# A change to a kernel

A Trainium2 kernel in raw Bass. Each change is traced through the code before it is run; then its result is given, and at the end why.

## The inputs

From the reference program:

~~~python
kernel_name = 'mk_adaln_d2_jaxref_r8_ff32f7'
~~~

The reference program's inputs, by name, type and shape:

~~~text
L0_attn_x: float32 [1, 1024, 512]
L0_attn_Wq: float32 [512, 512]
L0_attn_Wk: float32 [128, 512]
L0_attn_Wv: float32 [128, 512]
L0_attn_Wo: float32 [512, 512]
L0_ffn_gate_w: float32 [512, 8]
L0_ffn_up_w: float32 [512, 1024]
L0_ffn_down_w: float32 [1024, 512]
L0_ffn_fc1_w: float32 [512, 256]
L0_ffn_fc2_w: float32 [256, 512]
L0_ffn_expert_w: float32 [256, 256]
L0_ffn_ln_gamma: float32 [512]
L0_ffn_ln_beta: float32 [512]
L0_c: float32 [1, 512]
L0_wmod: float32 [512, 3072]
L1_attn_w_down: float32 [128, 512]
L1_attn_b_down: float32 [128]
L1_attn_w_up: float32 [512, 128]
L1_attn_b_up: float32 [512]
L1_attn_gate1: float32 []
L1_attn_hy_in_w: float32 [552, 128]
L1_attn_hy_conv_w: float32 [288, 1, 7]
L1_attn_hy_conv_b: float32 [288]
L1_attn_hy_dt_bias: float32 [4]
L1_attn_hy_A_log: float32 [4]
L1_attn_hy_D: float32 [4]
L1_attn_hy_fcD_w: float32 [4, 256]
L1_attn_hy_norm_w: float32 [256]
L1_attn_hy_out_w: float32 [128, 256]
L1_ffn_w1: float32 [1376, 512]
L1_ffn_w3: float32 [1376, 512]
L1_ffn_w2: float32 [512, 1376]
L1_ffn_lora_A1: float32 [16, 512]
L1_ffn_lora_B1: float32 [1376, 16]
L1_ffn_lora_A3: float32 [16, 512]
L1_ffn_lora_B3: float32 [1376, 16]
L1_ffn_lora_A2: float32 [16, 1376]
L1_ffn_lora_B2: float32 [512, 16]
L1_c: float32 [1, 512]
L1_wmod: float32 [512, 3072]
~~~

## The kernel

This version passes the check below. Parts that the changes do not touch are left out, as marked.

~~~python
from contextlib import ExitStack
import concourse.bass as bass
from concourse import mybir
F32 = mybir.dt.float32
F32R = mybir.dt.float32r
BF16 = mybir.dt.bfloat16
ALU = mybir.AluOpType
ACT = mybir.ActivationFunctionType
AXX = mybir.AxisListType.X
P = 128
T = 1024
D = 512
NT = T // P
KC = D // P
HALF = T // 2
NKV, G, DH = 8, 4, 16
# ... lines 17 to 29 left out
HT_W, ACT_W, WR_W = 0, 8192, 8192 + 22528
X_B = SB0 + 4 * AR_WORDS
XN_B = X_B + 16384
RAW_B = XN_B + 8192
FULL_B = RAW_B + 8192
MISC_B = FULL_B + 4096
HT_B = SB0
ACT_B = SB0 + 4 * ACT_W
WR_B = SB0 + 4 * WR_W
# ... lines 39 to 41 left out
        self.at = {}
    def add(self, name):
        assert name not in self.at, name
        self.at[name] = (self.n, 0)
        self.n += 1
# ... lines 47 to 50 left out
    def before(self, name, turn=0):
        base, per = self.at[name]
        return base + turn * per if per else base
class Banks:
    def __init__(self):
        self.count = [0] * 8
        self.at = {}
        self.next = 0
    def add(self, name, bank=None):
        assert name not in self.at, name
        if bank is None:
            bank = self.next
            self.next = (self.next + 1) % 8
        self.at[name] = (bank, self.count[bank], 0)
        self.count[bank] += 1
# ... lines 66 to 79 left out
MIXER = [("mid", 0, 0), ("in", 0, 0), ("ln", 0, 1), ("mid", 0, 1), ("fd", 0, 0), ("in", 0, 1),
         ("out", 0, 0), ("dg", 0, 0), ("scale", 0, 0), ("fd", 0, 1), ("in", 1, 0),
         ("out", 0, 1), ("dg", 0, 1), ("rest", 0, 0), ("scale", 0, 1), ("fd", 1, 0), ("in", 1, 1),
         ("out", 1, 0), ("dg", 1, 0), ("rest", 0, 1), ("scale", 1, 0), ("fd", 1, 1), ("up", 1, 0),
         ("out", 1, 1), ("dg", 1, 1), ("lora", 1, 1), ("scale", 1, 1), ("up", 1, 1)]
# ... lines 85 to 89 left out
MIXER_POOL.insert(MIXER_POOL.index(("up", 1, 0)), ("out", 1, 1))
MIXER_POOL.remove(("ln", 0, 1))
MIXER_POOL.insert(1, ("ln", 0, 1))
W2_PIECES = (HC1 + 1) // 2
W2_AHEAD = 4
def plan():
    banks, pieces, prods = Banks(), Order(), Order()
    banks.add("mod0", bank=0)
    banks.add("mod0T", bank=1)
# ... lines 99 to 109 stand in the diff
    banks.add("modT")
    for hf in range(2):
        for c in range(KC):
            banks.add(("aT", hf, c))
    def turned(L, hf):
        for c in range(KC):
            banks.add(("ln", L, hf, c))
# ... lines 117 to 120 left out
    for hf in range(2):
# ... lines 122 to 128 left out
    for hf in range(2):
# ... lines 130 to 136 left out
    for kind, y, hf in MIXER:
# ... lines 138 to 163 left out
    for hf in range(2):
# ... lines 165 to 172 left out
    banks.loop([x for j in range(2) for x in
                [("lora", "L", j), ("lora3", "L", j), ("h1", "L", j, 0), ("h3", "L", j, 0),
                 ("h1", "L", j, 1), ("h3", "L", j, 1)]], HC1 // 2 - 1)
    for k in range(W2_AHEAD):
        banks.add(("lora2", k))
    for hf in range(2):
# ... lines 179 to 209 left out
    for hf in range(2):
# ... lines 211 to 213 left out
    for hf in range(2):
# ... lines 215 to 283 left out
def adaln_two_blocks(nc, a, out):
    banks, pieces, prods = plan()
    with ExitStack() as ctx:
        cursor = [MISC_B]
        def at(name, shape, dt, offset=None):
            if offset is None:
                offset = cursor[0]
                size = 4 if dt in (F32, F32R) else 2
                for n in shape[1:]:
                    size *= n
                cursor[0] += (size + 31) // 32 * 32
            return nc.alloc_sbuf_tensor_at(name, shape, dt, offset=offset)
        def sem(name):
            return ctx.enter_context(nc.semaphore(name))
        AR = at("arena", [P, AR_WORDS], F32R, SB0)
        def ar(word, *dims):
            n = 1
            for d in dims:
                n *= d
            v = AR[:, word:word + n]
            if len(dims) == 2:
                v = v.rearrange("p (a b) -> p a b", b=dims[1])
            if len(dims) == 3:
                v = v.rearrange("p (a b c) -> p a b c", b=dims[1], c=dims[2])
            return v
        K = 256
        hT = [ar(HT_W, KC, T), ar(HT_W + KC * T, KC, T)]
        x = at("x", [P, NT, D], F32, X_B)
        xnb = at("xnb", [P, 4, D], F32, XN_B)
        raw = at("raw", [P, 2, 1024], F32, RAW_B)
        full = at("full", [P, 2, D], F32, FULL_B)
        Qst = at("Qst", [99, NKV, G, T], BF16, ACT_B)
        Kst = at("Kst", [99, NKV, T], BF16, ACT_B + 65536)
        vtok = at("vtok", [P, NT, P], F32, ACT_B + 81920)
        wkv = at("wkv", [P, KC, 2 * P], F32, ACT_B + 81920)
        vr = at("vr", [P, NT, 32], F32, ACT_B + 81920 + 4096)
# ... lines 320 to 326 stand in the diff
        qraw = [raw[:, 0, :], raw[:, 1, :], at("qraw3", [P, T], F32, XN_B + 4096)[:, :]]
        qsw = [at(f"qsw{k}", [P, T], F32, b)[:, :] for k, b in ((1, WR_B + 32 * 1024), (2, XN_B), (3, HT_B + 28 * 1024))]
        qacc = at("qacc", [P, T], F32, WR_B + 36 * 1024)
        qparts = at("qparts", [P, 3, T], BF16, WR_B + 40 * 1024)
        rq = [at(f"rq{k}", [P, HALF], F32, WR_B + b * 1024) for k, b in enumerate((36, 38, 46))]
        parts = [at(f"parts{k}", [P, 3, HALF], BF16, b)
                 for k, b in enumerate((WR_B + 40 * 1024, WR_B + 43 * 1024, XN_B))]
        wm0 = at("wm0", [P, KC, 1024], F32, ACT_B)
        wmr = at("wmr", [P, KC, MODW], F32, WR_B)
        att = at("att", [P, NT, D], F32, WR_B + 16 * 1024)
        pr = at("pr", [P, PRING, D], F32, HT_B)
        ot = at("ot", [P, 2, D], F32, HT_B + PRING * 2048)
        gabc = at("gabc", [P, D], F32, WR_B + 12 * 1024)
        gtmp = at("gtmp", [P, D], F32, WR_B + 14 * 1024)
        Wo = [ar(WR_W + 32 * K, KC, D), ar(WR_W + 40 * K, KC, D)]
# ... lines 342 to 395 left out
        mod0c = at("mod0c", [P, 8], F32)
# ... lines 397 to 416 left out
        C_C, C_G, C_BD, C_CW, C_CB, C_D, C_NW = 0, 8, 9, 10, 12, 14, 16
        ps = ctx.enter_context(nc.psum_tensor("ps", [P, 8, 512], F32))
# ... lines 419 to 422 left out
        full_b = [sem(f"bank{b}_full") for b in range(8)]
        read_b = [sem(f"bank{b}_read") for b in range(8)]
        raw_in = [sem(f"raw{s}_loaded") for s in range(2)]
        piece_done, piece_scaled = sem("piece_split"), sem("piece_scaled")
        x_in = [sem(f"x_half{h}_loaded") for h in range(2)]
        wm0_in = [sem(f"mod0_weights{kc}_loaded") for kc in range(KC)]
        trig_in = [sem(f"cos_sin{hf}_loaded") for hf in range(2)]
# ... lines 430 to 434 left out
        ln_hi, ln_lo_v, ln_lo_g = sem("ln_hi_ready"), sem("ln_lo_by_vector"), sem("ln_lo_by_gpsimd")
# ... lines 436 to 440 left out
        sw_done = sem("later_queries_swapped")
        kst_ones = sem("key_rows_of_ones_ready")
        q_out, k_rest = sem("later_query_parts_out"), sem("keys_of_later_heads_loaded")
# ... lines 444 to 451 stand in the diff
        modrow_out, wmr_in = sem("mod_piece_stored"), sem("mod_weights_loaded")
        t_full, exp_done, pv_done = sem("scoresT_ready"), sem("exp_done"), sem("pv_done")
        vr_ready, o_copied = sem("v_of_head_ready"), sem("ctx_copied")
# ... lines 455 to 475 left out
        def filled(eng, job, turn=0):
            b, n = banks.get(job, turn)
            eng.wait_ge(full_b[b], n + 1)
            return b
        def evacuated(eng, job, turn=0):
            b, n = banks.get(job, turn)
            eng.wait_ge(read_b[b], n + 1)
        def bank_of(eng, job, turn=0):
            b, n = banks.get(job, turn)
            if not (isinstance(n, int) and n == 0):
                eng.wait_ge(read_b[b], n)
            return b
        def piece_slot(name):
            return pieces.at[name][0] % 2
        def raw_loaded(eng, name, turn=0):
            base, per = pieces.at[name]
            eng.wait_ge(raw_in[base % 2], 16 * (base // 2 + 1) + (8 * per * turn if per else 0))
            return base % 2
        def weights(eng, name, turn=0):
            eng.wait_ge(piece_done, pieces.before(name, turn) + 1)
# ... lines 496 to 503 stand in the diff
            def link(self, ins):
                ins.then_inc(self.s, 1)
                self.n += 1
                if self.turn is None:
                    self.eng.wait_ge(self.s, self.n)
                else:
                    self.eng.wait_ge(self.s, self.turn * self.per + self.n)
            def tick(self, ins):
                ins.then_inc(self.s, 1)
                self.n += 1
            def wait(self):
                self.eng.wait_ge(self.s, self.n)
# ... lines 516 to 527 left out
        def _(sp):
            def load_piece(name, src, cols_, turn=0):
                n = pieces.before(name, turn)
                s = piece_slot(name)
                if not (isinstance(n, int) and n < 2):
                    sp.wait_ge(piece_done, n - 1)
                sp.dma_start(raw[:, s, 0:cols_], src).then_inc(raw_in[s], 16)
            sp.dma_start(cols[:, 0:18], a["cols"]).then_inc(c_in, 16)
            for t in range(4):
                sp.dma_start(x[:, t, :], a["x"][t * P:(t + 1) * P, :]).then_inc(x_in[0], 16)
            for kc in range(KC):
# ... lines 539 to 545 stand in the diff
                load_piece(("wqkv", k), wqkv_in[:, 2 * k:2 * k + 2, 0:D], 1024)
            sp.dma_start(rq[0][:, 0:2 * P], a["mask"]).then_inc(mask_in, 16)
            tok = [slice(0, HALF), slice(HALF, T)]
            for hf in range(2):
                sp.dma_start(cosb[:, tok[hf]], a["cos"][:, tok[hf]]).then_inc(trig_in[hf], 16)
                sp.dma_start(sinb[:, tok[hf]], a["sin"][:, tok[hf]]).then_inc(trig_in[hf], 16)
# ... lines 552 to 602 left out
            sp.wait_ge(modrow_out, 32 * NKV)
# ... lines 604 to 619 left out
            sp.wait_ge(s_read, ctx_at(NKV - 1) + 2)
# ... lines 621 to 668 left out
        def _(pe):
            def mm(outp, lhs, rhs, start, stop):
                return nc.tensor.matmul(outp, lhs, rhs, start=start, stop=stop, skip_group_check=True)
            def mm3(outp, lhs, rhs, start, stop):
                mm(outp, lhs[0], rhs[0], start, False)
                mm(outp, lhs[0], rhs[1], False, False)
                return mm(outp, lhs[1], rhs[0], False, stop)
            def hilo(pair, f):
                return f(pair[0]), f(pair[1])
# ... lines 678 to 690 left out
            for kc in range(KC):
                pe.wait_ge(wm0_in[kc], 16)
                for q in range(4):
                    last = mm(ps[32 * q:32 * q + 32, b, 0:256], sc32[:, kc, :, :].rearrange("p l m -> p (l m)"), wm0[:, kc, 256 * q:256 * q + 256],
                              kc == 0, kc == KC - 1)
            last.then_inc(full_b[b], 1)
            evacuated(pe, "mod0")
            pe.wait_ge(ident_in, 16)
            b = bank_of(pe, "mod0T")
            for k in range(2):
# ... lines 701 to 738 stand in the diff
                w = width(i, kh)
                before = slots_before(h, s)
                if not isinstance(before, int) or before >= 2:
# ... lines 742 to 744 left out
                for e in range(heads):
                    o = ps[:, 2 * slot + e // per, w * (e % per):w * (e % per) + w]
                    last = mm(o, Qst[0:KROWS, bass.ds(h, 1), g0 + e, i * P:(i + 1) * P]
# ... lines 748 to 750 left out
                    if diag:
                        last = mm(o[:, w - P:w], identb[:, :], maskb[:, 0, :], False, True)
# ... lines 753 to 823 left out
            for b in range(4):
                pe.wait_ge(read_b[b], banks.attn[b])
            pe.wait_ge(k_ones, 1)
            pe.wait_ge(kst_ones, 1)
            pe.wait_ge(k_in[0], 96)
# ... lines 829 to 842 stand in the diff
                s_unit(1, s)
            for b in range(4, 8):
                pe.wait_ge(read_b[b], banks.attn[b])
            head_body(0, True, True, False)
            with pe.Fori(0, NKV - 3) as k:
                head_body(k + 1, True, True, True)
            head_body(NKV - 2, True, False, True)
            head_body(NKV - 1, False, False, True)
            pv_round(NKV - 1, ROUNDS - 1)
            ctx_turn(NKV - 1, ctx_at(NKV - 1))
            pe.wait_ge(s_read, ctx_at(NKV - 1) + 2)
# ... lines 854 to 944 left out
            for kind, y, hf in MIXER:
# ... lines 946 to 995 left out
                elif kind == "up":
# ... lines 997 to 1000 left out
                    for t in range(4 * hf, 4 * hf + 4):
                        b = bank_of(pe, ("wup", t))
                        mm3(ps[:, b, :], hilo(hob, lambda h: h[:, tl(t)]), Wuo, True, True).then_inc(full_b[b], 1)
# ... lines 1004 to 1039 left out
            for q in range(1):
                for c in range(HC1):
# ... lines 1042 to 1045 left out
                    weights(pe, ("w2", c // 2))
# ... lines 1047 to 1052 left out
        def _(act):
            A = nc.scalar.activation
            chain = Chain(act, act_c)
            def ln_full(L, hf, c, scale, bias):
                b = filled(act, ("ln", L, hf, c))
# ... lines 1058 to 1066 stand in the diff
            tok = [slice(0, HALF), slice(HALF, T)]
            act.wait_ge(c_in, 16)
            A(sce[:, :], cols[:, 0:9], ACT.Exp, scale=-1.0).then_inc(c_exp, 1)
            act.wait_ge(consts, 2)
            A(Kst[KROWS:KROWS + 3, :, :].rearrange("p n t -> p (n t)"),
# ... lines 1072 to 1091 stand in the diff
                A(qraw[c - 1][:, tok[hf]], ps[:, b, :], ACT.Copy).then_inc(read_b[b], 1)
                evacuated(act, ("q", c, hf))
                nc.scalar.sem_inc(q_raw, 1)
            def part_hi(n):
                act.wait_ge(rope_q, n + 1)
                if n >= 3:
                    act.wait_ge(part_out[n % 3], 16)
                A(parts[n % 3][:, 0, :], rq[n % 3][:, :], ACT.Copy).then_inc(part_h, 1)
            def part_mid(n):
# ... lines 1101 to 1135 stand in the diff
                    act.wait_ge(s_full, ctx_at(n - 1) + 2)
                for b in range(2):
                    A(ot[:, b, :], ps[:, 6 + b, :], ACT.Copy).then_inc(o_copied, 1)
            def head_body(n, first):
                for k in range(NTU):
# ... lines 1141 to 1145 left out
                    A(pr[:, k % PRING, :], ps[:, 4 + k % 2, :], ACT.Exp, scale=float(DH) ** -0.5).then_inc(exp_done, 1)
            head_body(0, True)
            head_body(1, False)
            with act.Fori(0, NKV - 2) as k:
                head_body(k + 2, False)
            copy_ctx(NKV - 1)
# ... lines 1152 to 1155 left out
            for hf in range(2):
# ... lines 1157 to 1159 left out
                A(lg[:, tok[hf]], ps[0:NE, b, :], ACT.Copy).then_inc(read_b[b], 1)
                for m in range(2):
                    split_hi(("fc1", hf, m), lat[0][:, m, tok[hf]])
            def relu_unit(i, j, hf):
# ... lines 1164 to 1166 left out
                A(full[:, s, :], ps[:, b, :], ACT.Relu).then_inc(pr_first, 1)
# ... lines 1168 to 1182 left out
            ln_split(act, 1, 1)
# ... lines 1184 to 1190 left out
            act.wait_ge(s_top, 1)
            for t in range(NT):
                if t == NT - 1:
# ... lines 1194 to 1200 stand in the diff
                A(full[:, t % 2, :], ps[:, b, :], ACT.Copy, scale=s2[:, t:t + 1]).then_inc(read_b[b], 1)
            def w13_hi(piece, slot, job, turn=0):
                evacuated(act, job, turn)
                A(W13[slot][0][:, :, :, :].rearrange("p a c n -> p (a c n)"), raw[:, piece_slot(piece), :], ACT.Copy)\
                    .then_inc(w_hi, 1)
            def squares(y, hf):
                for m in range(2):
                    act.wait_ge(yz_ready, 4 * y + 2 * hf + m + 1)
                    if y == 1:
                        filled(act, ("hout", 0, hf))
                    A(yzr[0][:, m, tok[hf]], yz[:, m, tok[hf]], ACT.Copy).then_inc(yz_hi, 1)
                    A(sq[:, m, tok[hf]], yz[:, m, tok[hf]], ACT.Square).then_inc(sq_ready, 1)
            for kind, y, hf in MIXER:
                if kind == "ln":
                    act.wait_ge(y_var, NT)
                    for c in range(KC):
                        ln_full(2, 1, c, modc[:, 20 + c:21 + c], modc[:, 16 + c:17 + c])
                elif kind == "mid":
                    b = filled(act, ("mid", hf))
                    A(midf[:, tok[hf]], ps[:, b, :], ACT.Gelu, bias=cols[:, C_BD:C_BD + 1]).then_inc(read_b[b], 1)
                elif kind == "in":
                    for m in range(2):
# ... lines 1223 to 1226 left out
                        A(xs[:, m, tok[hf]], ps[:, b, :], ACT.Silu, scale=cols[:, C_CW + m:C_CW + m + 1],
                          bias=cols[:, C_CB + m:C_CB + m + 1]).then_inc(read_b[b], 1)
                        evacuated(act, ("xs", y, hf, m))
                        A(xsr[0][:, m, tok[hf]], xs[:, m, tok[hf]], ACT.Copy).then_inc(xs_hi, 1)
                    for m in range(2):
                        b = filled(act, ("z", y, hf, m))
                        A(sz[:, m, tok[hf]], ps[:, b, :], ACT.Silu).then_inc(read_b[b], 1)
                elif kind == "fd":
                    squares(y, hf)
                elif kind == "scale":
# ... lines 1237 to 1239 left out
                    A(rb[:, :], ps[:, b, :], ACT.Copy).then_inc(read_b[b], 1)
# ... lines 1241 to 1245 left out
            def gate_unit(i, name, c, halves=(0, 1)):
                for hf in halves:
# ... lines 1248 to 1250 left out
                    A(full[:, s, :], ps[:, b, :], ACT.Silu).then_inc(read_b[b], 1)
# ... lines 1252 to 1269 left out
            def w2_hi(c):
                act.wait_ge(w2_scaled, c + 1)
                A(W2[c][0], raw[:, piece_slot(("w2", c // 2)), D * (c % 2):D * (c % 2) + D], ACT.Copy).then_inc(w_hi, 1)
# ... lines 1273 to 1281 left out
        def _(dve):
# ... lines 1283 to 1288 left out
            def ln_finish(L, hf):
                chain.wait()
                for t in range(4):
                    ins = V.bn_aggr(mv[:, hf, t, :], st[:, t, :])
                    if t < 3:
                        chain.tick(ins)
                link(ins)
# ... lines 1296 to 1311 stand in the diff
                        dve.wait_ge(ln_hi, n + 1)
                        V.tensor_tensor(hT[1][:, c, tok[hf]], turned_chunk(c), hT[0][:, c, tok[hf]].bitcast(F32),
                                        ALU.subtract).then_inc(ln_lo_v, 1)
            def split_lo(order_n, job, hi, dst):
                dve.wait_ge(sp_hi, order_n + 1)
                b = banks.get(job)[0]
                V.tensor_tensor(dst, ps[:, b, :], hi.bitcast(F32), ALU.subtract).then_inc(read_b[b], 1)
# ... lines 1319 to 1336 left out
            def first_modulation():
# ... lines 1338 to 1342 left out
                V.tensor_scalar(mod0c[:, 4:8].rearrange("p (q k) -> p q k", k=2), cview[:, 2:4, :], 1.0, None, ALU.add)\
                    .then_inc(read_b[b], 1)
            swap = [p ^ 8 for p in range(32)]
            def rope_begin(n):
                job = ("q", 0, n // 2) if n % 2 else ("k", n // 2)
                b = filled(dve, job)
                V.stream_shuffle(rsw[:, n % 2, :], ps[:, b, :], swap).then_inc(rope_sw, 1)
                if n >= 3:
                    dve.wait_ge(part_l, n - 2)
                V.tensor_tensor(rq[n % 3][:, :], ps[:, b, :], cosb[:, tok[n // 2]], ALU.mult).then_inc(read_b[b], 1)
            def rope_end(n):
                evacuated(dve, ("q", 0, n // 2) if n % 2 else ("k", n // 2))
                dve.wait_ge(rope_sin, n + 1)
                V.tensor_tensor(rq[n % 3][:, :], rq[n % 3][:, :], rsw[:, n % 2, :], ALU.add).then_inc(rope_q, 1)
            def rope_rest(n):
                dve.wait_ge(part_h, n + 1)
                V.tensor_tensor(rq[n % 3][:, :], rq[n % 3][:, :], parts[n % 3][:, 0, :], ALU.subtract).then_inc(part_r, 1)
            for hf in range(2):
# ... lines 1361 to 1363 left out
                ln_finish(0, hf)
                ln_norm(0, hf)
                if hf:
# ... lines 1367 to 1390 stand in the diff
                slot = s % 2
                w = width(i, kh)
                per = min(heads, 512 // w)
# ... lines 1394 to 1397 left out
            def maxima(h):
# ... lines 1399 to 1409 left out
                V.tensor_tensor(mparts[:, 2, :], mt[:, 1, :], mparts[:, 1, :], ALU.subtract).then_inc(mt_parts, 1)
# ... lines 1411 to 1432 left out
            def swap_queries(c):
# ... lines 1434 to 1436 left out
                for half in range(2):
                    V.stream_shuffle(qsw[c - 1][:, tok[half]], qraw[c - 1][:, tok[half]], swap).then_inc(sw_done, 1)
            for s in range(NS):
# ... lines 1440 to 1446 stand in the diff
            maxima(0)
            for s in range(AHEAD):
                s_unit(1, s)
            head_body(0, True, True, False)
            dve.wait_ge(part_q, 3)
            with dve.Fori(0, NKV - 3) as k:
                chain.enter(k, 5)
                head_body(k + 1, True, True, True)
            chain.leave(NKV - 3)
            head_body(NKV - 2, True, False, True)
            dve.wait_ge(ga_in, 16)
            floor_gate(gabc[:, :], gtmp[:, :]).then_inc(ga_ready, 1)
            head_body(NKV - 1, False, False, True)
            ctx_norm(NKV - 1)
            b = filled(dve, "modT")
# ... lines 1462 to 1464 left out
            V.tensor_scalar(modc[:, 32:36], modc[:, 32:36], 1.0, None, ALU.add).then_inc(read_b[b], 1)
# ... lines 1466 to 1470 left out
            def add_x(job, t, other):
                b = filled(dve, job)
                V.tensor_tensor(x[:, t, :], ps[:, b, :], other, ALU.add).then_inc(read_b[b], 1)
# ... lines 1474 to 1496 left out
            for t in range(NT):
                ins = V.max(top[:, t, :], ps[:, b, NE * t:NE * t + NE])
            ins.then_inc(read_b[b], 1)
# ... lines 1500 to 1505 left out
            with dve.Fori(0, HC0 // 2) as i:
                for j in range(2):
                    for hf in range(2):
# ... lines 1509 to 1513 left out
                        V.tensor_tensor(xnb[:, s, :], ps[:, b, :], full[:, s, :], ALU.mult).then_inc(read_b[b], 1)
                        dve.wait_ge(pr_hi, k + 1)
                        c = bass.ds(2 * i + j, 1)
                        V.tensor_tensor(u[1][:, c, tok[hf]].rearrange("p o n -> p (o n)"), xnb[:, s, :],
                                        u[0][:, c, tok[hf]].rearrange("p o n -> p (o n)").bitcast(F32),
                                        ALU.subtract).then_inc(pr_lo, 1)
# ... lines 1520 to 1536 left out
            for t in range(NT + 1):
                if t == NT - 1:
                    ln_hi_(2, 0)
                if t < NT:
# ... lines 1541 to 1545 left out
                    V.tensor_tensor(yb[:, s, :], ps[:, b, :], full[:, s, :], ALU.add).then_inc(read_b[b], 1)
# ... lines 1547 to 1564 left out
            def merge(piece, jobs, turn=0):
                s = raw_loaded(dve, piece, turn)
                for which, job in enumerate(jobs):
                    b = filled(dve, job, turn)
                    r = raw[:, s, 512 * which:512 * which + 512]
                    V.scalar_tensor_tensor(out=r, in0=ps[:, b, :], scalar=2.0, in1=r, op0=ALU.mult, op1=ALU.add)\
                        .then_inc(read_b[b], 1)
            def centred(t):
                V.scalar_tensor_tensor(out=rt[:, t, :], in0=x[:, t, :], scalar=mv[:, t // 4, t % 4, 0:1], in1=Abc[:, :],
                                       op0=ALU.subtract, op1=ALU.mult).then_inc(rn_ready, 1)
# ... lines 1575 to 1578 left out
            def mean_squares(y, hf):
                b = filled(dve, ("ssq", y, hf))
                V.tensor_scalar(hms[:, :], ps[:, b, 0:4], 1.0 / DIN, EPS, ALU.mult, ALU.add).then_inc(read_b[b], 1)
            for kind, y, hf in MIXER:
# ... lines 1583 to 1598 left out
                elif kind == "fd":
                    for m in range(2):
# ... lines 1601 to 1604 left out
                        V.scalar_tensor_tensor(out=yz[:, m, tok[hf]], in0=ps[:, b, :], scalar=cols[:, C_D + m:C_D + m + 1],
                                               in1=xs[:, m, tok[hf]], op0=ALU.add, op1=ALU.mult).then_inc(read_b[b], 1)
# ... lines 1607 to 1610 left out
                    for m in range(2):
                        n = 4 * y + 2 * hf + m
                        dve.wait_ge(yz_hi, n + 1)
                        V.tensor_tensor(yzr[1][:, m, tok[hf]], yz[:, m, tok[hf]], yzr[0][:, m, tok[hf]].bitcast(F32),
                                        ALU.subtract).then_inc(yz_lo, 1)
# ... lines 1616 to 1626 left out
                elif kind == "scale":
# ... lines 1628 to 1630 left out
                    if y == 0:
                        V.tensor_tensor(o, ps[:, b, :], rb[:, :], ALU.mult).then_inc(read_b[b], 1)
                        evacuated(dve, ("hout", y, hf))
                    else:
                        V.scalar_tensor_tensor(out=o, in0=ps[:, b, :], scalar=alf[:, 1:2], in1=rb[:, :], op0=ALU.mult,
                                               op1=ALU.mult).then_inc(read_b[b], 1)
# ... lines 1637 to 1665 left out
            def gate_unit(i, name, c, halves=(0, 1)):
                for hf in halves:
# ... lines 1668 to 1672 left out
                    V.tensor_tensor(xnb[:, s, :], ps[:, b, :], full[:, s, :], ALU.mult).then_inc(read_b[b], 1)
                    dve.wait_ge(pr_hi, k + 1)
                    V.tensor_tensor(gT[1][:, bass.ds(c, 1), tok[hf]].rearrange("p o n -> p (o n)"), xnb[:, s, :],
                                    gT[0][:, bass.ds(c, 1), tok[hf]].rearrange("p o n -> p (o n)").bitcast(F32),
                                    ALU.subtract).then_inc(pr_lo, 1)
# ... lines 1678 to 1689 left out
            def merge2(c):
# ... lines 1691 to 1693 left out
                V.scalar_tensor_tensor(out=r, in0=ps[:, b, :], scalar=2.0, in1=r, op0=ALU.mult, op1=ALU.add)\
                    .then_inc(read_b[b], 1)
# ... lines 1696 to 1706 left out
        def _(pool):
# ... lines 1708 to 1712 left out
            def split(name, n, hi, lo, turn=0, loaded=False, last=True, at=0):
                s = piece_slot(name)
# ... lines 1715 to 1717 left out
                r = raw[:, s, at:at + n]
                link(tscopy(hi, r))
                ins = nc.gpsimd.tensor_tensor(lo, r, hi.bitcast(F32), ALU.subtract)
                if last:
                    ins.then_inc(piece_done, 1)
# ... lines 1723 to 1727 left out
                    nc.gpsimd.reg_add(count, value, 0)
                    pool.wait_ge(consts, 1)
                    pool.wait_ge(sem_, count)
# ... lines 1731 to 1756 stand in the diff
            def part_lo(n):
# ... lines 1758 to 1780 stand in the diff
                    pool.wait_ge(part_out[1], 16)
                else:
                    pool.wait_ge(q_out, 16 * (c - 1))
# ... lines 1784 to 1788 left out
                for k in range(2):
                    link(tscopy(qparts[:, k, :], qacc[:, :]))
                    rest_ = nc.gpsimd.tensor_tensor(qacc[:, :] if k == 0 else qparts[:, 2, :], qacc[:, :], qparts[:, k, :],
                                                    ALU.subtract)
# ... lines 1793 to 1811 left out
            nc.gpsimd.tensor_tensor(lpart[:, 2, :], lraw[:, :], lpart[:, 1, :], ALU.subtract).then_inc(lpart_ready, 1)
# ... lines 1813 to 1815 left out
            for j in range(KC):
                k, half = divmod(j, 2)
# ... lines 1818 to 1826 left out
            pool.wait_ge(s_read, ctx_at(NKV - 1) + 2)
# ... lines 1828 to 1833 left out
            def up_pieces(turn, j):
# ... lines 1835 to 1843 left out
                nc.gpsimd.tensor_tensor(Wd0[1][:, bass.ds(c, 1), :].rearrange("p o n -> p (o n)"),
                                        raw[:, piece_slot(("down", j)), 0:D],
                                        Wd0[0][:, bass.ds(c, 1), :].rearrange("p o n -> p (o n)").bitcast(F32),
                                        ALU.subtract).then_inc(piece_done, 1)
# ... lines 1848 to 1873 left out
            def w13_lo(slot, name, k):
                pool.wait_ge(w_hi, k + 1)
                nc.gpsimd.tensor_tensor(W13[slot][1].rearrange("p a b c -> p (a b c)"), raw[:, piece_slot(name), :],
                                        W13[slot][0].rearrange("p a b c -> p (a b c)").bitcast(F32),
                                        ALU.subtract).then_inc(piece_done, 1)
# ... lines 1879 to 1885 left out
            for kind, y, hf in MIXER_POOL:
                if kind == "ln":
                    ln_lo_(2, 1)
                elif kind == "in":
                    for m in range(2):
                        n = 4 * y + 2 * hf + m
                        pool.wait_ge(xs_hi, n + 1)
                        nc.gpsimd.tensor_tensor(xsr[1][:, m, tok[hf]], xs[:, m, tok[hf]],
                                                xsr[0][:, m, tok[hf]].bitcast(F32), ALU.subtract).then_inc(xs_lo, 1)
# ... lines 1895 to 1918 left out
            for c in range(HC1):
                pool.wait_ge(w_hi, HC1 + c + 1)
                ins = nc.gpsimd.tensor_tensor(W2[c][1], raw[:, piece_slot(("w2", c // 2)), D * (c % 2):D * (c % 2) + D],
                                              W2[c][0].bitcast(F32), ALU.subtract)
                if c % 2 or c == HC1 - 1:
                    ins.then_inc(piece_done, 1)
def _rope(np):
# ... lines 1926 to 1928 left out
    lo, hi = 1024 / 4.0, 1024 / 1.0
# ... lines 1930 to 1937 left out
def _layout(np, i):
# ... lines 1939 to 1944 left out
    wq = g("L0_attn_Wq").T.reshape(D, NKV, G, DH).transpose(0, 2, 1, 3).reshape(D, D)
# ... lines 1946 to 2004 left out
~~~

## The check

Each version is built for the chip and then run in the instruction-level simulator with its race detector on. The run must end, and the outputs must be finite and agree with the reference within bounds. A version can fail by a data race, a semaphore race, a deadlock, NaN or inf, wrong values, a read of memory that it has not written, or a refusal by the build. The simulator fills memory that was never written with NaN and refuses most reads of bytes that still belong to an earlier tile.

## Change 1, to the kernel above

~~~diff
--- before.py
+++ after.py
@@ -99,11 +99,10 @@
     for c in range(KC):
         banks.add(("ln", 0, 0, c), bank=2 + c)
     banks.add(("k", 0), bank=6)
-    banks.add(("v", 0), bank=7)
     for c in range(KC):
         banks.add(("ln", 0, 1, c), bank=c)
-    for name, b in ((("q", 0, 0), 4), (("k", 1), 5), (("q", 0, 1), 6), (("v", 1), 7), (("q", 1, 0), 4),
-                    (("q", 1, 1), 5), (("q", 2, 0), 6), (("q", 2, 1), 7), (("vT", 0), 4), (("vT", 1), 5),
+    for name, b in ((("q", 0, 0), 7), (("k", 1), 4), (("q", 0, 1), 5), (("v", 0), 6), (("q", 1, 0), 7),
+                    (("v", 1), 4), (("q", 1, 1), 5), (("q", 2, 0), 6), (("q", 2, 1), 7), (("vT", 0), 4), (("vT", 1), 5),
                     (("q", 3, 0), 6), (("q", 3, 1), 7)):
         banks.add(name, bank=b)
     banks.attn = list(banks.count)
@@ -320,7 +319,8 @@
         mt = at("mt", [32, 2, P], F32, ACT_B + 81920 + 5120)
         mparts = at("mparts", [32, 3, P], BF16, ACT_B + 81920 + 6144)
         maskb = at("maskb", [P, 2, P], BF16, ACT_B + 81920 + 7168)
-        Wqkv = [ar(WR_W, KC, 768), ar(WR_W + 3072, KC, 768)]
+        h0T = at("h0T", [P, KC, T], F32, HT_B)
+        wq = at("wq", [P, KC, D], F32, WR_B)
         cosb = at("cosb", [P, T], F32, WR_B + 24 * 1024)
         sinb = at("sinb", [P, T], F32, WR_B + 28 * 1024)
         rsw = at("rsw", [P, 2, HALF], F32, WR_B + 32 * 1024)
@@ -444,8 +444,7 @@
         k_in = [sem(f"keys_of_first_heads_loaded{hf}") for hf in range(2)]
         q0_in = [sem(f"queries_of_first_heads_loaded{hf}") for hf in range(2)]
         q_in = [None] + [sem(f"query_stacks{c}_loaded") for c in range(1, NKV // 2)]
-        wq_hi, wq2_in, wq2_done = (sem("qkv_weights_hi_ready"), sem("qkv_weights_2_loaded"),
-                                   sem("qkv_weights_2_split"))
+        wkv_in, wq_sorted = sem("key_value_weights_loaded"), sem("query_weights_sorted")
         k_ones = sem("k_ones_ready")
         s_full, s_read = sem("score_unit_ready"), sem("score_unit_read")
         nm_ready, mt_parts, mrow_in = sem("row_maxima_ready"), sem("max_parts_ready"), sem("max_rows_loaded")
@@ -496,8 +495,8 @@
         def turned_chunk(c):
             return full[:, c, :] if c < 2 else xnb[:, c, :]
         def ln_split(eng, L, hf):
-            eng.wait_ge(ln_lo_v, 2 * (2 * L + hf) + 2)
-            eng.wait_ge(ln_lo_g, 2 * (2 * L + hf) + 2)
+            eng.wait_ge(ln_lo_v, 2 * (2 * L + hf - 2) + 2)
+            eng.wait_ge(ln_lo_g, 2 * (2 * L + hf - 2) + 2)
         class Chain:
             def __init__(self, eng, s):
                 self.eng, self.s, self.n, self.turn = eng, s, 0, None
@@ -539,7 +538,7 @@
                 sp.dma_start(wm0[:, kc, :], a["wm0"][:, 1024 * kc:1024 * (kc + 1)]).then_inc(wm0_in[kc], 16)
             sp.dma_start(ident[:, :], a["ident"]).then_inc(ident_in, 16)
             wqkv_in = a["wqkv"].rearrange("p (c n) -> p c n", c=KC)
-            sp.dma_start(wkv[:, :, :], wqkv_in[:, :, D:D + 2 * P]).then_inc(wq2_in, 16)
+            sp.dma_start(wkv[:, :, :], wqkv_in[:, :, D:D + 2 * P]).then_inc(wkv_in, 16)
             for t in range(4, 8):
                 sp.dma_start(x[:, t, :], a["x"][t * P:(t + 1) * P, :]).then_inc(x_in[1], 16)
             for k in range(2):
@@ -701,38 +700,34 @@
                 last = nc.tensor.transpose(ps[:, b, k * P:(k + 1) * P], full[:, 0, k * P:(k + 1) * P], ident[:, :])
             last.then_inc(full_b[b], 1)
             ln_turn(0, 0)
-            def project(name, hf, cols_):
+            def project(name, hf, w, fresh=False):
                 b = bank_of(pe, name)
                 for kc in range(KC):
-                    last = mm3(ps[:, b, :], hilo(Wqkv, lambda w: cols_(w[:, kc, :])),
-                               hilo(hT, lambda h: h[:, kc, tok[hf]]), kc == 0, kc == KC - 1)
+                    if fresh:
+                        evacuated(pe, ("ln", 0, hf, kc))
+                    last = mm(ps[:, b, :], w[:, kc, :], h0T[:, kc, tok[hf]], kc == 0, kc == KC - 1)
                 last.then_inc(full_b[b], 1)
             def keys(hf):
-                project(("k", hf), hf, lambda w: w[:, D:D + P])
+                project(("k", hf), hf, wkv[:, :, 0:P], True)
             def values(hf):
-                project(("v", hf), hf, lambda w: w[:, D + P:D + 2 * P])
+                project(("v", hf), hf, wkv[:, :, P:2 * P])
             def queries(c, hf):
-                project(("q", c, hf), hf, lambda w: w[:, c * P:(c + 1) * P])
+                project(("q", c, hf), hf, wq[:, :, c * P:(c + 1) * P])
             def values_turn(hf):
                 evacuated(pe, ("v", hf))
                 b = bank_of(pe, ("vT", hf))
                 for t in range(4):
                     last = nc.tensor.transpose(ps[:, b, tl(t)], full[:, hf, tl(t)], ident[:, :])
                 last.then_inc(full_b[b], 1)
-            ln_split(pe, 0, 0)
-            pe.wait_ge(wq2_done, 1)
+            pe.wait_ge(wkv_in, 16)
             keys(0)
             ln_turn(0, 1)
-            values(0)
-            weights(pe, ("wqkv", 1))
+            pe.wait_ge(wq_sorted, KC)
             queries(0, 0)
-            ln_split(pe, 0, 1)
             keys(1)
             queries(0, 1)
-            values(1)
+            values(0)
             queries(1, 0)
-            queries(1, 1)
-            queries(2, 0)
             def s_unit(h, s):
                 slot = s % 2
                 i, g0, heads, kh = SUNITS[s]
@@ -829,14 +824,15 @@
             pe.wait_ge(q0_in[0], 96)
             for s in range(NS):
                 if s == LATER:
-                    queries(2, 1)
+                    values(1)
+                    queries(1, 1)
                     for hf in range(2):
                         values_turn(hf)
                     pe.wait_ge(k_in[1], 96)
                     pe.wait_ge(q0_in[1], 96)
                 s_unit(0, s)
-                if s in (9, 13):
-                    queries(3, (9, 13).index(s))
+                if s in (7, 10, 13, 16):
+                    queries(*divmod((7, 10, 13, 16).index(s) + 4, 2))
             max_turn(0)
             mod_step(0)
             for s in range(AHEAD):
@@ -1058,9 +1054,13 @@
                 half = 2 * L + hf
                 if c >= 2:
                     filled(act, ("ln", L, hf, KC - 1))
-                elif half:
-                    act.wait_ge(ln_lo_v if c % 2 else ln_lo_g, 2 * (half - 1) + 1)
+                elif half > 2:
+                    act.wait_ge(ln_lo_v if c % 2 else ln_lo_g, 2 * (half - 3) + 1)
                 A(turned_chunk(c), ps[:, b, :], ACT.Identity, scale=scale, bias=bias).then_inc(read_b[b], 1)
+            def ln_first(hf, c):
+                b = filled(act, ("ln", 0, hf, c))
+                A(h0T[:, c, tok[hf]], ps[:, b, :], ACT.Identity, scale=mod0c[:, 4 + c:5 + c], bias=mod0c[:, c:c + 1])\
+                    .then_inc(read_b[b], 1)
             def split_hi(job, dst):
                 b = filled(act, job)
                 A(dst, ps[:, b, :], ACT.Copy).then_inc(sp_hi, 1)
@@ -1072,20 +1072,16 @@
               ones[KROWS:KROWS + 3, 0:1].to_broadcast([3, NKV * T]), ACT.Copy).then_inc(kst_ones, 1)
             b = filled(act, "mod0")
             A(full[:, 0, 0:256], ps[:, b, 0:256], ACT.Copy).then_inc(read_b[b], 1)
-            def wkv_hi():
-                act.wait_ge(wq2_in, 16)
-                A(Wqkv[0][:, :, D:D + 2 * P], wkv[:, :, :], ACT.Copy).then_inc(wq_hi, 1)
-            def wq_by_heads(w, kc):
-                return w[:, kc, 0:D].rearrange("p (n g d) -> p g n d", n=NKV, g=G)
-            def wq_hi_(k):
+            def sort_queries(k):
                 s = raw_loaded(act, ("wqkv", k))
                 for c in range(2):
-                    A(wq_by_heads(Wqkv[0], 2 * k + c), raw[:, s, c * D:(c + 1) * D].rearrange("p (g n d) -> p g n d", g=G, n=NKV),
-                      ACT.Copy).then_inc(wq_hi, 1)
+                    ins = A(wq[:, 2 * k + c, :].rearrange("p (n g d) -> p g n d", n=NKV, g=G),
+                            raw[:, s, c * D:(c + 1) * D].rearrange("p (g n d) -> p g n d", g=G, n=NKV),
+                            ACT.Copy).then_inc(wq_sorted, 1)
+                act.wait_ge(wq_sorted, 2 * k + 2)
+                nc.scalar.sem_inc(piece_done, 1)
             def values_out(hf):
                 b = filled(act, ("v", hf))
-                if hf == 0:
-                    ln_split(act, 0, 1)
                 A(full[:, hf, :], ps[:, b, :], ACT.Copy).then_inc(read_b[b], 1)
             def queries_out(c, hf):
                 b = filled(act, ("q", c, hf))
@@ -1101,35 +1097,29 @@
                 act.wait_ge(part_r, n + 1)
                 A(parts[n % 3][:, 1, :], rq[n % 3][:, :], ACT.Copy).then_inc(part_m, 1)
             evacuated(act, "mod0T")
-            for c in range(2):
-                ln_full(0, 0, c, mod0c[:, 4 + c:5 + c], mod0c[:, c:c + 1])
-            wkv_hi()
-            for c in range(2, KC):
-                ln_full(0, 0, c, mod0c[:, 4 + c:5 + c], mod0c[:, c:c + 1])
-            wq_hi_(0)
-            wq_hi_(1)
-            for c in range(2):
-                ln_full(0, 1, c, mod0c[:, 4 + c:5 + c], mod0c[:, c:c + 1])
-            part_hi(0)
-            for c in range(2, KC):
-                ln_full(0, 1, c, mod0c[:, 4 + c:5 + c], mod0c[:, c:c + 1])
+            for c in range(KC):
+                ln_first(0, c)
+            for k in range(2):
+                sort_queries(k)
+            for c in range(KC):
+                ln_first(1, c)
+                if c == 1:
+                    part_hi(0)
             part_mid(0)
-            part_hi(1)
-            part_mid(1)
+            for n in range(1, 4):
+                part_hi(n)
+                part_mid(n)
             values_out(0)
-            part_hi(2)
-            part_mid(2)
-            part_hi(3)
-            part_mid(3)
+            queries_out(1, 0)
             values_out(1)
-            for c, hf in ((1, 0), (1, 1), (2, 0), (2, 1)):
-                queries_out(c, hf)
+            queries_out(1, 1)
             for hf in range(2):
                 b = filled(act, ("vT", hf))
                 A(vtok[:, 4 * hf:4 * hf + 4, :].rearrange("p t n -> p (t n)"), ps[:, b, :], ACT.Copy)\
                     .then_inc(read_b[b], 1)
-            for hf in range(2):
-                queries_out(3, hf)
+            for c in (2, 3):
+                for hf in range(2):
+                    queries_out(c, hf)
             def copy_ctx(n):
                 act.wait_ge(pv_done, n * ROUNDS + ROUNDS)
                 if not (isinstance(n, int) and n == 0):
@@ -1194,7 +1184,7 @@
                     act.wait_ge(y_var, t)
                     for c in range(KC):
                         ln_full(2, 0, c, modc[:, 20 + c:21 + c], modc[:, 16 + c:17 + c])
-                    act.wait_ge(ln_lo_v, 2 * (2 * 2 + 0) + 2)
+                    act.wait_ge(ln_lo_v, 2 * (2 * 2 - 2) + 2)
                 elif t >= 2:
                     act.wait_ge(y_var, t - 1)
                 b = filled(act, ("routed", t))
@@ -1296,16 +1286,16 @@
                 V.tensor_scalar(ve[:, :], mv[:, hf, :, 1], EPS, None, ALU.add).then_inc(ln_var, 1)
             def ln_norm(L, hf):
                 dve.wait_ge(ln_rstd, 2 * L + hf + 1)
-                if 2 * L + hf:
+                if 2 * L + hf > 2:
                     ln_split(dve, *divmod(2 * L + hf - 1, 2))
+                elif 2 * L + hf:
+                    filled(dve, ("ln", 0, 2 * L + hf - 1, KC - 1))
                 for t in range(4):
                     V.tensor_scalar(xnb[:, t, :], x[:, 4 * hf + t, :], mv[:, hf, t, 0:1], rs[:, hf, t:t + 1],
                                     ALU.subtract, ALU.mult).then_inc(ln_xn, 1)
-            def ln_hi_(L, hf, between=None):
+            def ln_hi_(L, hf):
                 for c in range(KC):
-                    n = 8 * L + 4 * hf + c
-                    if c == 2 and between:
-                        between()
+                    n = 8 * (L - 1) + 4 * hf + c
                     evacuated(dve, ("ln", L, hf, c))
                     V.tensor_copy(hT[0][:, c, tok[hf]], turned_chunk(c)).then_inc(ln_hi, 1)
                     if c % 2:
@@ -1367,24 +1357,15 @@
                     break
                 V.memset(vr[:, :, 16:32], 1.0).then_inc(v_ones, 1)
                 first_modulation()
-                ln_hi_(0, 0)
             dve.wait_ge(mask_in, 16)
             link(V.tensor_copy(maskb[:, :, :].rearrange("p a b -> p (a b)"), rq[0][:, 0:2 * P]))
-            dve.wait_ge(trig_in[0], 32)
-            rope_begin(0)
-            rope_end(0)
-            def first_queries():
-                rope_begin(1)
-                rope_rest(0)
-                rope_end(1)
-            ln_hi_(0, 1, first_queries)
-            rope_rest(1)
-            dve.wait_ge(trig_in[1], 32)
-            rope_begin(2)
-            rope_end(2)
-            rope_begin(3)
-            rope_rest(2)
-            rope_end(3)
+            for n in range(4):
+                if n % 2 == 0:
+                    dve.wait_ge(trig_in[n // 2], 32)
+                rope_begin(n)
+                if n:
+                    rope_rest(n - 1)
+                rope_end(n)
             rope_rest(3)
             def s_unit(h, s):
                 i, g0, heads, kh = SUNITS[s]
@@ -1440,7 +1421,7 @@
                 if s == LATER:
                     swap_queries(1)
                 s_unit(0, s)
-                if s == 9:
+                if s == 12:
                     swap_queries(2)
             swap_queries(3)
             evacuated(dve, ("vT", 1))
@@ -1731,26 +1712,12 @@
             def rstd(L, hf):
                 pool.wait_ge(ln_var, 2 * L + hf + 1)
                 nc.gpsimd.tensor_tensor(rs[:, hf, :], ve[:, :], mh[:, :], ALU.pow).then_inc(ln_rstd, 1)
-            def ln_lo_(L, hf, between=None):
+            def ln_lo_(L, hf):
                 for c in range(0, KC, 2):
-                    if c == 2 and between:
-                        between()
-                    n = 8 * L + 4 * hf + c
+                    n = 8 * (L - 1) + 4 * hf + c
                     pool.wait_ge(ln_hi, n + 1)
                     nc.gpsimd.tensor_tensor(hT[1][:, c, tok[hf]], turned_chunk(c), hT[0][:, c, tok[hf]].bitcast(F32),
                                             ALU.subtract).then_inc(ln_lo_g, 1)
-            def wkv_lo():
-                pool.wait_ge(wq_hi, 1)
-                nc.gpsimd.tensor_tensor(Wqkv[1][:, :, D:D + 2 * P], wkv[:, :, :], Wqkv[0][:, :, D:D + 2 * P].bitcast(F32),
-                                        ALU.subtract).then_inc(wq2_done, 1)
-            def wq_lo_(k):
-                s = piece_slot(("wqkv", k))
-                for c in range(2):
-                    pool.wait_ge(wq_hi, 2 * k + c + 2)
-                    hi, lo = [w[:, 2 * k + c, 0:D].rearrange("p (n g d) -> p g n d", n=NKV, g=G) for w in Wqkv]
-                    ins = nc.gpsimd.tensor_tensor(lo, raw[:, s, c * D:(c + 1) * D].rearrange("p (g n d) -> p g n d", g=G, n=NKV),
-                                                  hi.bitcast(F32), ALU.subtract)
-                ins.then_inc(piece_done, 1)
             def sines(n):
                 pool.wait_ge(rope_sw, n + 1)
                 nc.gpsimd.tensor_tensor(rsw[:, n % 2, :], rsw[:, n % 2, :], sinb[:, tok[n // 2]], ALU.mult).then_inc(rope_sin, 1)
@@ -1758,23 +1725,15 @@
                 pool.wait_ge(part_m, n + 1)
                 nc.gpsimd.tensor_tensor(parts[n % 3][:, 2, :], rq[n % 3][:, :], parts[n % 3][:, 1, :], ALU.subtract)\
                     .then_inc(part_l, 1)
-            rstd(0, 0)
-            ln_lo_(0, 0, wkv_lo)
-            rstd(0, 1)
-            wq_lo_(0)
-            pool.wait_ge(trig_in[0], 32)
-            sines(0)
-            wq_lo_(1)
-            def first_queries():
-                sines(1)
-                part_lo(0)
-            ln_lo_(0, 1, first_queries)
-            part_lo(1)
-            pool.wait_ge(trig_in[1], 32)
-            sines(2)
-            sines(3)
-            part_lo(2)
-            part_lo(3)
+            for hf in range(2):
+                rstd(0, hf)
+            for n in range(5):
+                if n < 4:
+                    if n % 2 == 0:
+                        pool.wait_ge(trig_in[n // 2], 32)
+                    sines(n)
+                if n:
+                    part_lo(n - 1)
             def rope_queries(c):
                 if c == 1:
                     pool.wait_ge(part_out[0], 32)
~~~

### Trace

1. Hunks in order.
 - plan(): banks 4 to 7 are reassigned for k, q and v.
 - Buffers: `Wqkv` goes; `h0T` (HT_B, 4·1024·4 = 16384 bytes) and `wq` (WR_B, 8192 bytes) come, both F32.
 - Semaphores: `wq_hi`, `wq2_in`, `wq2_done` are replaced by `wkv_in`, `wq_sorted`.
 - `ln_split`: counts shift by one layer.
 - SP: `wkv` load signals `wkv_in`.
 - PE: projections become single F32 matmuls on `h0T`; values(1) and the queries from (1,1) on are in the score loop (s = LATER, 7, 10, 13, 16).
 - ACT: `ln_full` counts shift; `ln_first`, `sort_queries` are new; the order changes.
 - DVE: `ln_norm` waits, `ln_hi_` counts, rope loop, `swap_queries(2)` at s = 12.
 - Pool: `ln_lo_` counts; weight splitting removed; rope loop.

2. Bank counts, run by hand. Bank 4: ln(0,0,2) 0, k1 1, v1 2, vT0 3. Bank 5: ln(0,0,3) 0, q01 1, q11 2, vT1 3. Bank 6: k0 0, v0 1, q20 2, q30 3. Bank 7: q00 0, q10 1, q21 2, q31 3. Banks 0 to 3 end at 2. PE order is k0, q00, k1, q01, v0, q10, then v1, q11, vT0, vT1, then q20, q21, q30, q31: ascending within every bank. `banks.attn` is 2 for banks 0 to 3 and 4 for banks 4 to 7, and each job has one `read_b` increment, so the two attention waits can be met.

3. Does the loop reach s = 16? NS is left out. From `per = min(heads, 512 // w)` and two banks per slot, G = 4 heads give 1, 1, 2, 2, 3, 3, 4, 4 units for i = 0..7: 20, with the second token half starting at unit 6. That fits 16 < 20 and a LATER before 7, but the table itself is unseen.

4. Are the new operands legal and written first? `w[:, kc, :]` is [128, 128], `h0T[:, kc, tok[hf]]` is [128, 512], both F32, and the output is one 2 KiB bank; the Trainium skill's TensorE page allows a 128×512 moving operand for all dtypes. `wkv` is covered by `pe.wait_ge(wkv_in, 16)`. `wq` is covered by `pe.wait_ge(wq_sorted, KC)`: two pieces times two increments is 4. `h0T` is covered by `evacuated(pe, ("ln", 0, hf, kc))` in `keys(hf)`; queries and values of a half come after its keys on PE. Queries(0,0) runs before keys(1), but reads half 0 only.

5. What overlaps them? `vtok` shares the bytes of `wkv` (ACT_B + 81920, 4096 bytes each), and values(1) now reads `wkv` late. ACT writes `vtok` after `filled(act, ("vT", hf))`; values_turn follows values(1) on PE, whose matmuls complete in program order, so the write is later. `pr` covers `h0T`, but `exp` follows score work issued after queries(3,1). `wmr` covers `wq`; its load wait is left out, and mod_step(0) comes after the loop.

6. `raw` reuse: `sort_queries` reads both slots; queries_out later writes them on ACT. `act.wait_ge(wq_sorted, 2 * k + 2)` has seen the reads complete. Only then does `nc.scalar.sem_inc(piece_done, 1)` run, so this sequencer increment does not outrun the activations. It yields 1 and 2, the same values Pool gave for the two wqkv pieces. Could a Pool increment for a later piece meet a wait for 2? The load of piece 2 goes into `raw`, which is `qraw`; the SP waits are left out, but it must follow use of the later queries.

7. Is `full` safe? It now holds mod0 columns and then v. `evacuated(act, "mod0T")` precedes `values_out`, so the transposes have read it. For `xnb`, `ln_norm(0, 1)` waits `filled(dve, ("ln", 0, 0, 3))`, full_b[5] ≥ 1, PE's last transpose of that half. For L=1, hf=0 it is ("ln",0,1,3), full_b[3] ≥ 2. `parts[2]` lies on XN_B; `part_hi(2)` comes after all four `ln_first(1, c)`, which waited for the second transposes.

8. Layer norm counts. L=1, hf=0: `ln_hi` n = 0..3, `ln_split` wants 2. L=1, hf=1: n = 4..7, wants 4. L=2, hf=0: n = 8.., wants 6, as in the changed ACT line. `ln_full` for half 3 wants 1, meaning the first chunk of half 2 was consumed. Half 2 has no wait on `ln_lo_v` or `ln_lo_g`, since no earlier half makes lo parts; `full`'s v readers were seen through vT. Each half still gives two increments to each semaphore.

9. Rope chain, for a cycle. DVE trip 0: begin(0), end(0). Pool sines(0) feeds it. ACT part_hi(0), after ln_first(1,1), wants rope_q 1. Keys(0) needs only ln_first(0) and the `wkv` load, and ln_turn(0,1) needs banks 0 to 3 read once: no cycle. Trip 1: begin(1) wants q00, which needs `wq_sorted` 4, given before ln_first(1). rope_rest(0) wants part_h 1, available. rope_end(1) wants sines(1), which Pool issues before part_lo(0). Trip 2: begin(2) wants k1, hence ln_first(1, all), which ACT finishes before part_mid(0). Trip 3: begin(3) wants part_l 1; Pool gives it after part_m 1, from part_r 1 in trip 1. rope_end(3) wants sines(3), after part_lo(1), which wants part_m 2, from rope_rest(1) in trip 2. It runs through.

10. Are `rsw` and `rq` reused safely? begin(2) overwrites rsw slot 0 last read by rope_end(0); between them `dve.wait_ge(part_h, 1)` implies rope_q 1, so that read has completed. begin(3) likewise follows part_h 2. rq[0] is held by `part_l`.

11. Later queries. ACT takes v0, q10, v1, q11, vT0, vT1, q20, q21, q30, q31, the order of PE. v1 needs k1 read (bank 4 ≥ 2, by begin(2)); vT0 needs v1 read (≥ 3); vT1 needs q11 read (≥ 3). DVE's `swap_queries(1)` at LATER follows q11 on PE. `swap_queries(2)` follows unit 12, after q21 at 10; its target XN_B was `parts[2]`, whose store precedes k_in[1], waited by PE at LATER. `qsw[2]` at HT_B + 28 KiB lies beyond `h0T`'s 16 KiB.

12. Weighing: no printed line leads to a fault. The riskiest new access is the late `values(1)` read of `wkv` under `vtok`, closed by `filled(act, ("vT", hf))`. The residue is in unseen lines: the `wmr` load wait against queries(3,1) at s = 16, and NS. The forecast is a pass.

Verdict before the run: it passes the check (chance of passing: 84 in 100).

### Result

The version passed the check. It also gave the right result on a Trainium2 chip.

## Why change 1 passed

A near version deadlocked:

~~~text
DeadlockException: Deadlock detected!
simulate(): machine quiescent with 17 timeline(s) still parked — deadlock:
  core 0 I-2833: parked on SemWait { wait: SyncWait { sync_type: semaphore, id: 203, ant_name: Some("mid_lo_ready"), wait_mode: sem_ge_imm, wait_value: Some(1), wait_reg: None }, receive_overhead_ns: 12 }
  core 0 I-391: parked on SemWait { wait: SyncWait { sync_type: semaphore, id: 118, ant_name: Some("piece_split"), wait_mode: sem_ge_imm, wait_value: Some(27), wait_reg: None }, receive_overhead_ns: 0 }
[cut]
~~~

From that version to this one:

~~~diff
--- before.py
+++ after.py
@@ -1185,5 +1185,5 @@
                     for c in range(KC):
                         ln_full(2, 0, c, modc[:, 20 + c:21 + c], modc[:, 16 + c:17 + c])
-                    act.wait_ge(ln_lo_v, 2 * (2 * 2 + 0) + 2)
+                    act.wait_ge(ln_lo_v, 2 * (2 * 2 - 2) + 2)
                 elif t >= 2:
                     act.wait_ge(y_var, t - 1)
~~~

The change removes the layer-0 halves from `ln_hi_` and `ln_lo_`, so `ln_lo_v` no longer counts them. The printed DVE code increments it only for odd c: twice for each half. With halves 2 to 7 remaining, it stands at 2, 4, 6, 8, 10 and 12 after each.

Every printed wait on it must drop by four. `ln_split` subtracts 2 inside its product, `ln_full` uses `2 * (half - 3) + 1`, and the wait written out by hand in ACT's routed loop becomes `2 * (2 * 2 - 2) + 2`, which is 6: exactly the end of half 4.

The near version kept `2 * (2 * 2 + 0) + 2`, which is 10. Only 6 is reached there, and the next two need ACT's later `ln_full(2, 1, ...)`, queued behind that wait. So ACT stays there at t = NT - 1. The printed waits, `mid_lo_ready` at 1 and `piece_split` at 27, are likely consequences; the message is cut and does not show the ACT wait. The versions differ in that line alone, which pins it.

The deciding rule, that a wait may not ask for more than the increments before it can give, comes from the code. The version passed in the simulator and gave the right result on the chip.

The trace in hindsight. The forecast was right. Step 8 decided it: it recounts two increments per half and reaches "wants 6, as in the changed ACT line", the very wait that deadlocked the near version at 10. It did not say that the old value would be unreachable, and step 12 named the late `wkv` read as the riskiest place instead. Step 3's unit table, step 5's load of `wmr`, step 6's reload of `raw` and step 11's store of `parts[2]` rest on left-out lines. The pass found no fault in those on the schedule that was run; the chip's right result agrees.

To carry over. When a change removes some of the stages that increment a counting semaphore, recount the total and check every remaining wait on it, including thresholds written out by hand outside the shared helper.
